# A change to a kernel

A Trainium2 kernel in raw Bass. Each change is traced through the code before it is run; then its result is given, and at the end why.

## The inputs

The reference program's inputs, by name, type and shape:

~~~text
x: float32 [32, 128, 512]
ctx_2048: float32 [32, 128, 512]
mask_BxS2_bk0: bool [32, 128]
L0_attn_wq: float32 [512, 512]
L0_attn_wk: float32 [512, 512]
L0_attn_wv: float32 [512, 512]
L0_attn_wout: float32 [512, 512]
L0_attn_lambda_q1: float32 [64]
L0_attn_lambda_q2: float32 [64]
L0_attn_lambda_k1: float32 [64]
L0_attn_lambda_k2: float32 [64]
L0_attn_subln_weight: float32 [128]
L0_ffn_gate_weight: float32 [128, 512]
L0_ffn_gate_up_proj: float32 [48, 384, 512]
L0_ffn_down_proj: float32 [48, 512, 192]
L0_ffn_old_to_new: int32 [128]
~~~

## The kernel

This version passes the check below. Parts that the changes do not touch are left out, as marked.

~~~python
import math
from contextlib import ExitStack
import numpy as np
import concourse.bass as bass
from concourse import mybir
FP32 = mybir.dt.float32
FP32R = mybir.dt.float32r
BF16 = mybir.dt.bfloat16
I32 = mybir.dt.int32
U8 = mybir.dt.uint8
ALU = mybir.AluOpType
ACT = mybir.ActivationFunctionType
AX = mybir.AxisListType
P = 128
NB = 32
DM = 512
KC = DM // P
NH2 = 8
HALF = 64
NF = HALF // 2
H = NH2 // 2
M = 128
NEXP = 128
E = 48
INTER = 192
CAP = 192
HS = CAP // 2
T = NB * P
EPS = 1e-5
INV_SCALING = float(P) ** 0.5
XSCALE = float(DM) ** -0.5
LAMBDA_INIT = 0.8 - 0.6 * math.exp(-0.3 * 12)
BIG = 1e30
TOKEN = DM + E
ROW = TOKEN + 1
SLOTS = CAP * E
SPARE = 2 * P
class Batch:
    def __init__(self, pair, off, limit):
        self.pair, self.off, self.limit = pair, off, limit
        self.parity = off % 2
        self.half = pair + off // 2
        self.index = 2 * pair + off
    def exists(self):
        return not isinstance(self.pair, int) or 0 <= self.index < self.limit
    def first(self):
        return isinstance(self.pair, int) and self.index == 0
    def is_(self, n):
        return isinstance(self.pair, int) and self.index == n
    def back(self, n):
        return Batch(self.pair, self.off - n, self.limit)
    def next(self):
        return Batch(self.pair, self.off + 1, self.limit)
class Steps:
    def __init__(self, sem, names):
        self.sem, self.names = sem, names.split()
    def after(self, b, name):
        return len(self.names) * b.index + self.names.index(name) + 1
def moved(b, per_batch):
    return b.half * (16 * per_batch) + 16 * per_batch
def decoder_layer(nc, x, ctx_rows, ctx_t, mask, weights, lambdas, subln, gate, gate_up, down_proj,
                  old_to_new, cos_sin, out):
    records = nc.dram_tensor("slot_records", (SLOTS, ROW), FP32, kind="Internal").ap()
    stack = ExitStack()
    with stack:
        def sb(name, shape, dt=FP32):
            return stack.enter_context(nc.sbuf_tensor(name, shape, dt))
        def sem(name):
            return stack.enter_context(nc.semaphore(name))
        w_raw = sb("w_raw", [P, 2, KC, DM])
        w_high = sb("w_high", [P, 4, KC, DM], FP32R)
        w_low = sb("w_low", [P, 4, KC, DM], FP32R)
        W_Q, W_K, W_V, W_OUT = range(4)
# ... lines 74 to 110 left out
        v_sb = sb("v_sb", [P, 2, DM])
        neg_max = sb("neg_max", [P, 2, H])
        neg_max_s = sb("neg_max_s", [P, 2, H])
        probs = sb("probs", [P, 2, H, P])
# ... lines 115 to 150 left out
        row = sb("row", [P, 2, ROW])
        xn3_t = sb("xn3_t", [P, KC, P])
        logits = sb("logits", [P, E])
        top8 = sb("top8", [P, 8])
# ... lines 155 to 157 left out
        lexp = sb("lexp", [P, E])
        lexp_chosen = sb("lexp_chosen", [P, E])
        wsum = sb("wsum", [P, 1])
        winv = sb("winv", [P, 1])
        taken = sb("taken", [P, E])
        pos = sb("pos", [P, E])
        fits = sb("fits", [P, E])
        address = sb("address", [P, E])
        key = sb("key", [P, E])
        slot8 = sb("slot8", [P, 8])
        slot_idx = sb("slot_idx", [P, 2, 8], I32)
        gu_sb = sb("gu_sb", [P, 2, KC, 2 * INTER])
        dn_both = sb("dn_both", [P, 2, 2 * DM])
        dn_sb, dn2_sb = dn_both[:, :, 0:DM], dn_both[0:INTER - P, :, DM:2 * DM]
        assert 2 * (INTER - P) == P
        blank = dn_both[:, :, :].rearrange("p e n -> p (e n)")[:, 0:2 * ROW].rearrange("p (q n) -> p q n", q=2)
        slot_table = sb("slot_table", [P, E * 2], I32)
        scatter_idx = sb("scatter_idx", [P, 2, 2], I32)
        rows = w_raw[:, :, :, :].rearrange("p a c n -> p (a c n)")[:, 0:4 * ROW]\
            .rearrange("p (e h n) -> p e h n", e=2, h=2)
        weight_of = [sb("weight_even", [P, 2]), sb("weight_odd", [P, 2])]
        PART = (P, CAP - P)
        def part(h):
            return slice(h * P, h * P + PART[h])
        def split_buffers(w):
            flat = w[:, :, :, :].rearrange("p m c n -> p (m c n)")
            at = 0
            for parts, *shape in ((P, 2, KC, 2 * INTER), (P, 2, KC, CAP), (P, 2, 1, DM), (P, 2, 1, DM),
                                  (P, 2, 1, CAP), (P, 2, 1, CAP)):
                size = int(np.prod(shape))
                yield flat[0:parts, at:at + size].rearrange("p (e c n) -> p e c n", e=2, c=shape[1])
                at += size
        gu_high, rows_high, dn_high, dn2_both, h1_high, h2_twice = split_buffers(w_high)
        gu_low, rows_low, dn_low, _, h1_low, h2_rest = split_buffers(w_low)
        dn2_high, dn2_low = dn2_both[0:INTER - P], dn2_both[INTER - P:P]
        h2_high, h2_again, h2_low = h2_twice[0:INTER - P], h2_twice[INTER - P:P], h2_rest[0:INTER - P]
        silu1 = sb("silu1", [P, CAP])
        silu2 = sb("silu2", [INTER - P, CAP])
        h1 = sb("h1", [P, CAP])
        h2 = sb("h2", [INTER - P, CAP])
        y = qk_both[:, :].rearrange("p (e h n) -> p e h n", e=2, h=2)
        ps = stack.enter_context(nc.psum_tensor("ps", [P, 8, DM], FP32))
        bank_ta, bank_tb = ps[:, 0, :], ps[:, 1, :]
        banks_qk = ps[:, 2:4, :]
        bank_r = ps[:, 4, :]
        xscore_ps, logit_ps = bank_r[:, 0:M], bank_r[:, M:M + E]
        count_ps = bank_r[:, 2 * M:2 * M + 2 * E]
        bank_o = ps[:, 5, :]
        banks_s = ps[:, 6:8, :]
        bank_v = ps[:, 6, :]
        def blocks(bank):
            return bank.rearrange("p (c n) -> p c n", n=P)
        s_blank = sem("constants_filled")
        s_made = sem("constants_made")
        d_w = [sem(f"weights_loaded{m}") for m in range(4)]
        s_rope = sem("rope_table_loaded")
        s_split_a = sem("weights_high_made")
        s_split_v = sem("weights_low_made")
        s_late = sem("late_weights_loaded")
        once = Batch(0, 0, 1)
        setup_v = Steps(sem("setup_by_vector"), "prod sum old new gap lambda gate absent")
        setup_t = Steps(sem("setup_by_tensor"), "gate")
        setup_a = Steps(sem("setup_by_scalar"), "exp")
# ... lines 221 to 238 left out
        att_t = Steps(sem("attend_tensor"), "scores diffT pv")
        hds_t = Steps(sem("heads_tensor"), "headsT")
        hds_a = Steps(sem("heads_scalar"), "headsT high")
        att_o = Steps(sem("attend_tensor_project"), "proj")
        att_a = Steps(sem("attend_scalar"), "exp diffT square")
        att_v = Steps(sem("attend_vector"), "max negmax inv coef weighted diff sqmean heads")
        att_l = Steps(sem("attend_vector_low"), "low")
        att_p = Steps(sem("attend_pool"), "rstd")
        crs_v = Steps(sem("cross_vector"), "x1 stats aggr eps normed kept score max shifted")
        crs_b = Steps(sem("cross_vector_bias"), "bias")
        crs_p = Steps(sem("cross_pool"), "rstd")
        crs_t = Steps(sem("cross_tensor"), "xT scores probsT readout")
        crs_a = Steps(sem("cross_scalar"), "xT exp probsT")
        out_v = Steps(sem("readout_vector"), "inv coef x2 stats aggr eps normed")
        out_p = Steps(sem("readout_pool"), "rstd")
        rte_t = Steps(sem("route_tensor"), "xT logits counts")
        rte_a = Steps(sem("route_scalar"), "xT exp")
        rte_v = Steps(sem("route_vector"), "logits top8 rest chosen negmax pos taken")
        slt_v = Steps(sem("slots_vector"), "wsum winv fits weights addr key slot8 slots token")
        d_gu = [sem("gate_up_loaded0"), sem("gate_up_loaded1")]
        d_dn = [sem("down_loaded0"), sem("down_loaded1")]
        d_rows = [sem("rows_loaded0"), sem("rows_loaded1")]
        d_add = [sem("outputs_added0"), sem("outputs_added1")]
        gup_t = Steps(sem("gate_up_tensor"), "first second")
        gup_a = Steps(sem("gate_up_scalar"), "silu1 silu2 high1 high2 again")
        gup_v = Steps(sem("gate_up_vector"), "h1 h2 low1 low2")
        wgu_a = Steps(sem("gate_up_weights_scalar"), "high")
        wgu_v = Steps(sem("gate_up_weights_vector"), "low")
        wdn_a = Steps(sem("down_weights_scalar"), "high high2")
        wdn_v = Steps(sem("down_weights_vector"), "low low2")
        ffn_t = Steps(sem("rows_tensor"), "rowsT0 rowsT1")
        ffn_a = Steps(sem("rows_scalar"), "high0 high1")
        ffn_v = Steps(sem("rows_vector"), "low0 low1")
        ffn_w = Steps(sem("rows_vector_kept"), "tokens weight")
        dwn_t = Steps(sem("down_tensor"), "y0 y1")
        dwn_i = Steps(sem("down_vector_index"), "index")
        dwn_v = Steps(sem("down_vector"), "y1")
        dwn_a = Steps(sem("down_scalar"), "y0")
        def raw(m):
            if m == 2:
                return gu_sb[:, :, :, :].rearrange("p e c n -> p (e c n)")[:, 0:KC * DM]\
                    .rearrange("p (c n) -> p c n", c=KC)
            return w_raw[:, m % 3, :, :]
        block = stack.enter_context(nc.Block())
        SKEW = {"norm": 0, "project": 1, "attend": 2, "cross": 3, "route": 4, "slots": 5}
        PAIRS, FIRST, LAST = (NB + 6) // 2, 4, NB // 2 - 1
        def turns(eng, turn, after_first=None):
            def trip(pair):
                for j in range(2):
                    turn({k: Batch(pair, j - s, NB) for k, s in SKEW.items()})
                    if after_first and isinstance(pair, int) and 2 * pair + j == 0:
                        after_first()
            for pair in range(FIRST):
                trip(pair)
            with eng.Fori(FIRST, LAST) as pair:
                trip(pair)
            for pair in range(LAST, PAIRS):
                trip(pair)
        ESKEW = {"gather": 0, "turn": 1, "up": 2, "down": 3}
        EPAIRS, EFIRST, ELAST = (E + 4) // 2, 3, E // 2
        def expert_turns(eng, turn):
            def trip(pair):
                for j in range(2):
                    turn({k: Batch(pair, j - s, E) for k, s in ESKEW.items()})
            for pair in range(EFIRST):
                trip(pair)
            with eng.Fori(EFIRST, ELAST) as pair:
                trip(pair)
            for pair in range(ELAST, EPAIRS):
                trip(pair)
        LOW_PIECES, HIGH_PIECES = 4, 2
        s_paced = {nc.vector.engine: sem("vector_paced"), nc.gpsimd.engine: sem("pool_paced"),
                   nc.scalar.engine: sem("scalar_paced")}
        def settled(eng):
            eng.sem_inc(s_paced[eng.engine], 1)
        @block.sync
        def _(sp):
            def load_first():
                for m in range(3):
                    sp.dma_start(raw(m), weights[m * P:(m + 1) * P, :, :]).then_inc(d_w[m], 16)
                    if m == 0:
                        sp.dma_start(rope_tab[:, :, :], cos_sin).then_inc(s_rope, 16)
                load_x(Batch(0, 1, NB))
            def load_late():
                for n in range(4):
                    sp.dma_start(lam_in[:, n, :], lambdas[n].partition_broadcast(P)).then_inc(s_late, 16)
                sp.dma_start(subln_sb[:, :], subln.rearrange("(p o) -> p o", o=1)).then_inc(s_late, 16)
                sp.dma_start(o2n_i[:, :], old_to_new.rearrange("(p o) -> p o", o=1)).then_inc(s_late, 16)
                sp.dma_start(gate_sb[:, :], gate).then_inc(s_late, 16)
                sp.dma_start(mask_sb[:, :], mask.partition_broadcast(P)).then_inc(s_late, 16)
                sp.wait_ge(s_split_v, 1)
                sp.dma_start(raw(3), weights[3 * P:4 * P, :, :]).then_inc(d_w[3], 16)
            def load_gate_up(e):
                if e.back(2).exists():
                    sp.wait_ge(wgu_v.sem, wgu_v.after(e.back(2), "low"))
                sp.dma_start(gu_sb[:, e.parity, :, :], gate_up[bass.ds(e.index * P, P), :, :])\
                  .then_inc(d_gu[e.parity], 16)
            def load_down(e):
                if e.back(2).exists():
                    sp.wait_ge(wdn_v.sem, wdn_v.after(e.back(2), "low2"))
                sp.dma_start(dn_sb[:, e.parity, :], down_proj[bass.ds(e.index * INTER, P), :])\
                  .then_inc(d_dn[e.parity], 16)
                sp.dma_start(dn2_sb[:, e.parity, :], down_proj[bass.ds(e.index * INTER + P, INTER - P), :])\
                  .then_inc(d_dn[e.parity], 16)
            def load_rows(e):
                if e.back(2).exists():
                    sp.wait_ge(ffn_t.sem, ffn_t.after(e.back(2), "rowsT1"))
                    sp.wait_ge(ffn_w.sem, ffn_w.after(e.back(2), "weight"))
                sp.dma_start(rows[:, e.parity, 0, :], records[bass.ds(e.index * CAP, P), :])\
                  .then_inc(d_rows[e.parity], 16)
                sp.dma_start(rows[0:PART[1], e.parity, 1, :], records[bass.ds(e.index * CAP + P, PART[1]), :])\
                  .then_inc(d_rows[e.parity], 16)
            def load_experts():
                sp.wait_ge(s_split_v, 3)
                sp.wait_ge(s_spare, 16)
                sp.wait_ge(s_empty, 16 * LOW_PIECES)
                sp.wait_ge(s_empty_high, 16 * HIGH_PIECES)
                for off in range(2):
                    load_gate_up(Batch(0, off, E))
                    load_down(Batch(0, off, E))
            by_rank = records.rearrange("(e r) n -> r e n", r=CAP)
            def fill_low(g):
                n = E // LOW_PIECES
                sp.wait_ge(s_blank_rec, 1)
                sp.dma_start(by_rank[0:P, g * n:(g + 1) * n, :], blank[:, 0:1, :].to_broadcast([P, n, ROW]))\
                  .then_inc(s_empty, 16)
            def fill_high(g):
                n = E // HIGH_PIECES
                source = blank[g * (CAP - P):(g + 1) * (CAP - P), 1:2, :]
                sp.dma_start(by_rank[P:CAP, g * n:(g + 1) * n, :],
                             source.to_broadcast([CAP - P, n, ROW])).then_inc(s_empty_high, 16)
            def load_x(n):
                if n.back(2).exists():
                    sp.wait_ge(ln1_a.sem, ln1_a.after(n.back(2), "normed"))
                sp.dma_start(x_ln[:, n.parity, :], x[bass.ds(n.index * P, P), :])\
                  .then_inc(d_xln[n.parity], 16)
# ... lines 375 to 425 left out
        def _(pool):
# ... lines 427 to 448 left out
            def turn(b):
                n, p, a, c, o, s = (b[k] for k in ("norm", "project", "attend", "cross", "route", "slots"))
                def scatter(*ks):
                    for k in ks:
                        pool.indirect_dma_start(
                            out=records,
                            out_offset=bass.IndirectOffsetOnAxis(ap=slot_idx[:, s.parity, k:k + 1], axis=0),
                            in_=row[:, s.parity, :], in_offset=None,
                            bounds_check=SLOTS - 1, oob_is_err=False)\
                            .then_inc(d_last[k] if s.is_(NB - 1) else d_slot[s.parity], 16)
                def scale(steps, ready, b_, rstd, mv):
                    if b_.exists():
                        pool.wait_ge(ready.sem, ready.after(b_, "eps"))
                        pool.tensor_tensor(rstd[:, :], mv[:, 1:2], neg_half[:, 0:1], ALU.pow).then_inc(steps.sem, 1)
                def scatter_ready():
                    pool.wait_ge(slt_v.sem, slt_v.after(s, "token"))
                    settled(pool)
# ... lines 466 to 497 left out
                if p.exists():
# ... lines 499 to 501 left out
                    pool.tensor_tensor(qk_rot[:, 0:NH2, 1, :], qk_cos[:, 0:NH2, 1, :], qk_sin[:, 0:NH2, 0, :],
                                       ALU.add).then_inc(rope_p.sem, 1)
                if early:
                    scatter(4, 5)
# ... lines 506 to 516 left out
            def expert_turn(b):
                d = b["down"]
                if d.exists():
# ... lines 520 to 525 left out
                    for h in range(2):
                        pool.indirect_dma_start(
# ... lines 528 to 530 left out
                            bounds_check=T + SPARE - 1, oob_is_err=True,
                            compute_op=ALU.add).then_inc(d_add[d.parity], 16)
            for par in range(2):
                pool.wait_ge(d_x2[par], 16 * NB // 2)
            expert_turns(pool, expert_turn)
        @block.scalar
        def _(act):
            def copy(dst, src, steps, scale=None):
                if scale is None:
                    act.activation(dst, src, ACT.Copy).then_inc(steps.sem, 1)
                else:
                    act.activation(dst, src, ACT.Copy, scale=scale).then_inc(steps.sem, 1)
            def split(m):
                act.wait_ge(d_w[m], 16)
                act.activation(w_high[:, m, :, :], raw(m), ACT.Copy).then_inc(s_split_a, 1)
            def turn(b):
                n, p, a, c, r = (b[k] for k in ("norm", "project", "attend", "cross", "route"))
# ... lines 548 to 565 left out
                if a.exists():
# ... lines 567 to 569 left out
                    for s in range(2):
                        for h in range(H):
                            last = act.activation(probs[:, s, h, :], blocks(banks_s[:, s, :])[:, h, :], ACT.Exp,
                                                  bias=neg_max_s[:, s, h:h + 1], scale=INV_SCALING,
                                                  accum_out=prob_sum[:, s, h:h + 1])
                    last.then_inc(att_a.sem, 1)
                if r.exists():
                    act.wait_ge(rte_t.sem, rte_t.after(r, "xT"))
# ... lines 578 to 596 left out
                if a.exists():
# ... lines 598 to 600 left out
                    for h in range(H):
                        last = act.activation(squares[:, h, :], blocks(bank_o)[:, h, :], ACT.Square,
                                              accum_out=sq_sum[:, h:h + 1])
                    last.then_inc(att_a.sem, 1)
                if c.exists():
                    act.wait_ge(crs_t.sem, crs_t.after(c, "probsT"))
                    copy(xprobs_t[:, :], bank_ta[:, 0:P], crs_a)
                if p.exists():
                    act.wait_ge(prj_t.sem, prj_t.after(p, "v"))
                    if p.back(2).exists():
                        act.wait_ge(att_t.sem, att_t.after(p.back(2), "pv"))
                    copy(v_sb[:, p.parity, :], bank_v, prj_a)
                if p.exists():
                    act.wait_ge(prj_t.sem, prj_t.after(p, "qT"))
                    if p.back(1).exists():
                        act.wait_ge(att_t.sem, att_t.after(p.back(1), "scores"))
                    copy(q_t[:, :, :], blocks(bank_tb), prj_a)
                    act.wait_ge(prj_t.sem, prj_t.after(p, "kT"))
                    copy(k_t[:, :, :], blocks(bank_ta), prj_a)
                if r.exists():
                    act.wait_ge(rte_v.sem, rte_v.after(r, "negmax"))
                    if r.back(1).exists():
                        act.wait_ge(slt_v.sem, slt_v.after(r.back(1), "wsum"))
                    act.activation(lexp[:, :], logits[:, :], ACT.Exp, bias=lneg_max[:, :])\
                        .then_inc(rte_a.sem, 1)
                if p.first():
                    act.wait_ge(s_late, 16 * 8)
                    act.wait_ge(setup_v.sem, setup_v.after(once, "sum"))
                    act.activation(lam_exp[:, :], lam_sum[:, :], ACT.Exp).then_inc(setup_a.sem, 1)
                if a.first():
                    split(3)
            split(0)
            turns(act, turn)
            def expert_turn(b):
                t, u, d = b["turn"], b["up"], b["down"]
                if t.exists():
                    act.wait_ge(d_gu[t.parity], moved(t, 1))
                    if t.back(2).exists():
                        act.wait_ge(gup_t.sem, gup_t.after(t.back(2), "second"))
                    copy(gu_high[:, t.parity, :, :], gu_sb[:, t.parity, :, :], wgu_a)
                if u.exists():
                    act.wait_ge(gup_t.sem, gup_t.after(u, "first"))
                    if u.back(1).exists():
                        act.wait_ge(gup_v.sem, gup_v.after(u.back(1), "h2"))
                    act.activation(silu1[:, :], ps[:, 2, 0:CAP], ACT.Silu).then_inc(gup_a.sem, 1)
                    act.wait_ge(gup_t.sem, gup_t.after(u, "second"))
                    act.activation(silu2[:, :], ps[0:INTER - P, 3, 0:CAP], ACT.Silu).then_inc(gup_a.sem, 1)
                if t.exists():
                    for h in range(2):
                        act.wait_ge(ffn_t.sem, ffn_t.after(t, f"rowsT{h}"))
                        if t.back(2).exists():
                            act.wait_ge(gup_t.sem, gup_t.after(t.back(2), "second"))
                        copy(rows_high[:, t.parity, :, part(h)],
                             ps[:, h, 0:KC * PART[h]].rearrange("p (c n) -> p c n", c=KC), ffn_a)
                if u.exists():
                    if u.back(2).exists():
                        act.wait_ge(dwn_t.sem, dwn_t.after(u.back(2), "y1"))
                    for h, dst, name in ((h1, h1_high, "h1"), (h2, h2_high, "h2")):
                        act.wait_ge(gup_v.sem, gup_v.after(u, name))
                        copy(dst[:, u.parity, 0, :], h[:, :], gup_a)
                    copy(h2_again[:, u.parity, 0, :], h2[:, :], gup_a)
                if d.exists():
                    act.wait_ge(dwn_t.sem, dwn_t.after(d, "y0"))
                    act.wait_ge(ffn_w.sem, ffn_w.after(d, "weight"))
                    if d.back(2).exists():
                        act.wait_ge(d_add[d.back(2).parity], moved(d.back(2), 2))
                    copy(y[:, d.parity, 0, :], ps[:, 4, :], dwn_a, scale=weight_of[d.parity][:, 0:1])
                if u.exists():
                    act.wait_ge(d_dn[u.parity], moved(u, 2))
                    if u.back(2).exists():
                        act.wait_ge(dwn_t.sem, dwn_t.after(u.back(2), "y1"))
                    copy(dn_high[:, u.parity, 0, :], dn_sb[:, u.parity, :], wdn_a)
                    copy(dn2_high[:, u.parity, 0, :], dn2_sb[:, u.parity, :], wdn_a)
            expert_turns(act, expert_turn)
        @block.vector
        def _(dve):
            def split(m):
                dve.wait_ge(s_split_a, m + 1)
                dve.tensor_tensor(w_low[:, m, :, :], raw(m), w_high[:, m, :, :].bitcast(FP32), ALU.subtract)\
                    .then_inc(s_split_v, 1)
            def setup_attention():
                dve.wait_ge(s_late, 16 * 8)
                dve.tensor_tensor(lam_prod[:, :, :], lam_in[:, 0:2, :], lam_in[:, 2:4, :], ALU.mult)\
                    .then_inc(setup_v.sem, 1)
                dve.wait_ge(setup_v.sem, setup_v.after(once, "prod"))
# ... lines 686 to 697 left out
            def setup_router():
                dve.memset(taken[:, :], 0.0)
                dve.wait_ge(setup_t.sem, setup_t.after(once, "gate"))
                dve.tensor_copy(gate_new[:, :, :], ps[:, 7, 0:KC * E]
                                .rearrange("p (c e) -> p c e", c=KC)).then_inc(setup_v.sem, 1)
                dve.tensor_scalar(absent_bias[:, :], ps[:, 7, KC * E:(KC + 1) * E], -1.0, BIG,
                                  ALU.add, ALU.mult).then_inc(setup_v.sem, 1)
                dve.wait_ge(setup_v.sem, setup_v.after(once, "absent"))
            def turn(b):
                n, p, a, c, r, s = (b[k] for k in ("norm", "project", "attend", "cross", "route", "slots"))
                def sum_of_chosen():
                    dve.wait_ge(rte_a.sem, rte_a.after(s, "exp"))
                    dve.scalar_tensor_tensor(lexp_chosen[:, :], lexp[:, :], 1.0, chosen[:, :],
                                             ALU.mult, ALU.mult, accum_out=wsum[:, :]).then_inc(slt_v.sem, 1)
                def fit():
                    dve.wait_ge(slt_v.sem, slt_v.after(s, "wsum"))
                    dve.reciprocal(winv[:, :], wsum[:, :]).then_inc(slt_v.sem, 1)
                    dve.scalar_tensor_tensor(fits[:, :], pos[:, :], float(CAP), chosen[:, :],
                                             ALU.is_lt, ALU.mult).then_inc(slt_v.sem, 1)
                def weigh():
                    dve.wait_ge(slt_v.sem, slt_v.after(s, "winv"))
                    dve.tensor_scalar(row[:, s.parity, DM:TOKEN], lexp_chosen[:, :], winv[:, :], None,
                                      ALU.mult).then_inc(slt_v.sem, 1)
                    dve.tensor_tensor(address[:, :], slot_base[:, :], pos[:, :], ALU.subtract).then_inc(slt_v.sem, 1)
                def make_key():
                    dve.wait_ge(slt_v.sem, slt_v.after(s, "addr"))
                    dve.tensor_tensor(key[:, :], address[:, :], fits[:, :], ALU.mult).then_inc(slt_v.sem, 1)
                def take_top():
                    dve.wait_ge(slt_v.sem, slt_v.after(s, "key"))
                    settled(dve)
                    dve.max(slot8[:, :], key[:, :]).then_inc(slt_v.sem, 1)
                def make_index():
                    dve.wait_ge(slt_v.sem, slt_v.after(s, "slot8"))
                    if s.back(2).exists():
                        dve.wait_ge(d_slot[s.back(2).parity], moved(s.back(2), 8))
                    dve.tensor_scalar(slot_idx[:, s.parity, :], slot8[:, :], -1.0, float(SLOTS),
                                      ALU.mult, ALU.add).then_inc(slt_v.sem, 1)
                def give_token():
                    dve.tensor_scalar_add(row[:, s.parity, TOKEN:ROW].bitcast(I32),
                                          token_ids[:, bass.ds(s.index, 1)], 0.0).then_inc(slt_v.sem, 1)
# ... lines 738 to 751 left out
                if r.exists():
                    dve.wait_ge(out_v.sem, out_v.after(r, "inv"))
                    dve.tensor_scalar(xcoef[:, :], xneg_max[:, :], BIG, xinv[:, :],
                                      ALU.is_lt, ALU.mult).then_inc(out_v.sem, 1)
                if s.exists() and not s_first:
                    fit()
                if r.exists():
# ... lines 759 to 762 left out
                    dve.scalar_tensor_tensor(x2[:, r.parity, :], bank_r, xcoef[:, :], x1[:, r.parity, :],
                                             ALU.mult, ALU.add).then_inc(out_v.sem, 1)
                if s.exists() and not s_first:
                    weigh()
# ... lines 767 to 806 left out
                if r.exists():
# ... lines 808 to 810 left out
                    dve.tensor_scalar(row[:, r.parity, 0:DM], x2[:, r.parity, :], mv3[:, 0:1], rstd3[:, :],
                                      ALU.subtract, ALU.mult).then_inc(out_v.sem, 1)
                if n.exists():
                    dve.wait_ge(d_xln[n.parity], moved(n, 1))
# ... lines 815 to 839 left out
                if n.exists():
                    dve.wait_ge(ln1_p.sem, ln1_p.after(n, "rstd"))
                    dve.scalar_tensor_tensor(shift1[:, :], mv1[:, 0:1], -1.0, rstd1[:, :],
                                             ALU.mult, ALU.mult).then_inc(ln1.sem, 1)
                if c.exists():
                    dve.wait_ge(crs_v.sem, crs_v.after(c, "stats"))
# ... lines 846 to 856 left out
                if c.exists():
                    if c.back(1).exists():
                        dve.wait_ge(crs_v.sem, crs_v.after(c.back(1), "score"))
                    dve.tensor_scalar(mask_bias[:, :], mask_row, -1.0, BIG, ALU.add, ALU.mult).then_inc(crs_b.sem, 1)
                    dve.wait_ge(crs_p.sem, crs_p.after(c, "rstd"))
                    if c.back(1).exists():
                        dve.wait_ge(crs_t.sem, crs_t.after(c.back(1), "xT"))
                    dve.tensor_scalar(xn2[:, :], x1[:, c.parity, :], mv2[:, 0:1], rstd2[:, :],
                                      ALU.subtract, ALU.mult).then_inc(crs_v.sem, 1)
                if a.exists():
                    dve.wait_ge(att_v.sem, att_v.after(a, "weighted"))
                    if a.back(1).exists():
                        dve.wait_ge(att_t.sem, att_t.after(a.back(1), "diffT"))
                    for h in range(H):
                        last = dve.scalar_tensor_tensor(diff[:, h, :], probs[:, 0, h, :], coef[:, 0, h:h + 1],
                                                        weighted[:, h, :], ALU.mult, ALU.add)
                    last.then_inc(att_v.sem, 1)
                def rotary(buf, i):
                    qk = banks_qk.rearrange("p a (g f) -> p (a g) f", f=NF)
                    dve.tensor_tensor(
                        buf[:, :, :, :].rearrange("p g r f -> p (g r) f"), qk,
                        rope_tab[:, i:i + 1, :].to_broadcast([P, 4 * NH2, NF]), ALU.mult).then_inc(rope.sem, 1)
                if p.first():
                    dve.wait_ge(s_rope, 16)
# ... lines 881 to 886 left out
                if r.exists():
# ... lines 888 to 890 left out
                    if r.back(1).exists():
                        dve.wait_ge(rte_a.sem, rte_a.after(r.back(1), "exp"))
                    dve.tensor_tensor(logits[:, :], logit_ps, absent_bias[:, :], ALU.add).then_inc(rte_v.sem, 1)
                if c.exists():
                    dve.wait_ge(crs_t.sem, crs_t.after(c, "scores"))
                    dve.tensor_tensor(xscore_kept[:, :], xscore_ps, mask_row, ALU.mult).then_inc(crs_v.sem, 1)
                if r.exists():
                    dve.wait_ge(rte_v.sem, rte_v.after(r, "logits"))
# ... lines 899 to 931 left out
                if r.exists():
                    dve.wait_ge(rte_t.sem, rte_t.after(r, "counts"))
                    dve.tensor_tensor(pos[:, :], count_ps[:, 0:E], taken[:, :], ALU.add).then_inc(rte_v.sem, 1)
                    dve.wait_ge(rte_v.sem, rte_v.after(r, "pos"))
                    dve.tensor_tensor(taken[:, :], count_ps[:, E:2 * E], taken[:, :], ALU.add).then_inc(rte_v.sem, 1)
                if a.exists():
                    dve.wait_ge(att_a.sem, att_a.after(a, "square"))
                    dve.tensor_scalar(sq_mean[:, :], sq_sum[:, :], 1.0 / P, EPS, ALU.mult, ALU.add)\
                        .then_inc(att_v.sem, 1)
                if a.exists():
# ... lines 942 to 944 left out
                    dve.tensor_tensor(heads[:, :, :], blocks(bank_o),
                                      rstd_h[:, :].unsqueeze(2).to_broadcast([P, H, P]), ALU.mult)\
                                          .then_inc(att_v.sem, 1)
                if p.first():
                    setup_attention()
                if a.first():
                    split(3)
                if c.first():
                    setup_router()
            turns(dve, turn, lambda: split(0))
            def left_by(dst, src, high):
                return dve.tensor_tensor(dst, src, high.bitcast(FP32), ALU.subtract)
            def expert_turn(b):
                t, u, d = b["turn"], b["up"], b["down"]
                if t.exists():
                    dve.wait_ge(wgu_a.sem, wgu_a.after(t, "high"))
                    if t.back(2).exists():
                        dve.wait_ge(gup_t.sem, gup_t.after(t.back(2), "second"))
                    left_by(gu_low[:, t.parity, :, :], gu_sb[:, t.parity, :, :],
                            gu_high[:, t.parity, :, :]).then_inc(wgu_v.sem, 1)
                if d.exists():
                    dve.wait_ge(ffn_w.sem, ffn_w.after(d, "tokens"))
                    if d.back(2).exists():
                        dve.wait_ge(d_add[d.back(2).parity], moved(d.back(2), 2))
                    dve.tensor_scalar_add(scatter_idx[:, d.parity, :],
                                          slot_table[:, bass.ds(2 * d.index, 2)], 0.0).then_inc(dwn_i.sem, 1)
                if u.exists():
                    dve.wait_ge(gup_a.sem, gup_a.after(u, "silu1"))
                    if u.back(1).exists():
                        dve.wait_ge(gup_v.sem, gup_v.after(u.back(1), "low2"))
                        dve.wait_ge(gup_a.sem, gup_a.after(u.back(1), "again"))
                    dve.tensor_tensor(h1[:, :], silu1[:, :], ps[:, 2, CAP:2 * CAP], ALU.mult).then_inc(gup_v.sem, 1)
                    dve.wait_ge(gup_a.sem, gup_a.after(u, "silu2"))
                    dve.tensor_tensor(h2[:, :], silu2[:, :], ps[INTER - P:P, 3, 0:CAP], ALU.mult)\
                        .then_inc(gup_v.sem, 1)
                if t.exists():
                    for h in range(2):
                        dve.wait_ge(ffn_a.sem, ffn_a.after(t, f"high{h}"))
                        if t.back(2).exists():
                            dve.wait_ge(gup_t.sem, gup_t.after(t.back(2), "second"))
                        left_by(rows_low[:, t.parity, :, part(h)],
                                ps[:, h, 0:KC * PART[h]].rearrange("p (c n) -> p c n", c=KC),
                                rows_high[:, t.parity, :, part(h)]).then_inc(ffn_v.sem, 1)
                if u.exists():
                    if u.back(2).exists():
                        dve.wait_ge(dwn_t.sem, dwn_t.after(u.back(2), "y1"))
                    dve.wait_ge(gup_a.sem, gup_a.after(u, "high1"))
                    left_by(h1_low[:, u.parity, 0, :], h1[:, :], h1_high[:, u.parity, 0, :]).then_inc(gup_v.sem, 1)
                    dve.wait_ge(gup_a.sem, gup_a.after(u, "high2"))
                    if u.first():
                        dve.memset(h2_rest[INTER - P:P].bitcast(FP32), 0.0)
                    left_by(h2_low[:, u.parity, 0, :], h2[:, :], h2_high[:, u.parity, 0, :]).then_inc(gup_v.sem, 1)
                if d.exists():
                    dve.wait_ge(dwn_t.sem, dwn_t.after(d, "y1"))
                    dve.wait_ge(ffn_w.sem, ffn_w.after(d, "weight"))
                    dve.tensor_scalar(y[0:PART[1], d.parity, 1, :], ps[0:PART[1], 5, :],
                                      weight_of[d.parity][0:PART[1], 1:2], None, ALU.mult).then_inc(dwn_v.sem, 1)
                if u.exists():
                    dve.wait_ge(wdn_a.sem, wdn_a.after(u, "high"))
                    left_by(dn_low[:, u.parity, 0, :], dn_sb[:, u.parity, :], dn_high[:, u.parity, 0, :])\
                        .then_inc(wdn_v.sem, 1)
                    dve.wait_ge(wdn_a.sem, wdn_a.after(u, "high2"))
                    left_by(dn2_low[:, u.parity, 0, :], dn2_sb[:, u.parity, :],
                            dn2_high[:, u.parity, 0, :]).then_inc(wdn_v.sem, 1)
# ... lines 1009 to 1022 left out
        def _(pe):
            def gate_columns():
                pe.wait_ge(setup_v.sem, setup_v.after(once, "new"))
                for c in range(KC):
                    pe.matmul(ps[:, 7, c * E:(c + 1) * E], gate_sb[:, c * P:(c + 1) * P], is_new[:, :],
                              start=True, stop=True)
                pe.matmul(ps[:, 7, KC * E:(KC + 1) * E], ones[:, :], is_new[:, :],
                          start=True, stop=True).then_inc(setup_t.sem, 1)
            def transpose4(bank, src):
                for c in range(KC):
                    last = pe.transpose(blocks(bank)[:, c, :], src(c), ident[:, :])
                return last
            def product(dst, left, right, n=KC):
                for c in range(n):
                    last = pe.matmul(dst, left(c), right(c), start=(c == 0), stop=(c == n - 1))
                return last
            def product_r(dst, high, low, m, first):
                if first:
                    pe.wait_ge(s_split_v, m + 1)
                parts = [(high, w_high), (high, w_low), (low, w_high)]
                for n, (left, right) in enumerate(parts):
                    for c in range(KC):
                        last = pe.matmul(dst, left[:, c, :], right[:, m, c, :], start=(n == 0 and c == 0),
                                         stop=(n == 2 and c == KC - 1))
                    yield last
            def turn(b):
# ... lines 1049 to 1056 left out
                if a.exists():
# ... lines 1058 to 1061 left out
                    for h in range(H):
                        for s in range(2):
                            half = slice(s * HALF, (s + 1) * HALF)
                            last = pe.matmul(blocks(banks_s[:, s, :])[:, h, :], q_t[half, h, :], k_t[half, h, :],
                                             start=True, stop=True)
                    last.then_inc(att_t.sem, 1)
                if c.exists():
                    pe.wait_ge(att_v.sem, att_v.after(c, "heads"))
# ... lines 1070 to 1094 left out
                if p.exists():
                    *_, last = product_r(banks_qk[:, 1, :], xn1_high, xn1_low, W_K, p.first())
                    last.then_inc(prj_t.sem, 1)
                if r.exists():
                    pe.wait_ge(rte_a.sem, rte_a.after(r, "xT"))
# ... lines 1100 to 1123 left out
                if a.exists():
# ... lines 1125 to 1127 left out
                    for h in range(H):
                        last = pe.matmul(blocks(bank_o)[:, h, :], diff_t[:, h, :],
                                         v_sb[:, a.parity, h * P:(h + 1) * P], start=True, stop=True)
                    last.then_inc(att_t.sem, 1)
                if p.exists():
                    next(v).then_inc(prj_t.sem, 1)
# ... lines 1134 to 1147 left out
                        pe.wait_ge(att_a.sem, att_a.after(a, "diffT"))
                    rot = qk_rot[:, :, :, :].rearrange("p g r f -> p (g r f)")
                    transpose4(bank_tb, lambda k: rot[:, k * P:(k + 1) * P]).then_inc(prj_t.sem, 1)
                    pe.wait_ge(rope.sem, rope.after(p, "imag_k"))
                    if c.exists():
                        pe.wait_ge(crs_a.sem, crs_a.after(c, "probsT"))
                    transpose4(bank_ta, lambda k: rot[:, DM + k * P:DM + (k + 1) * P]).then_inc(prj_t.sem, 1)
                if c.exists():
                    pe.wait_ge(crs_a.sem, crs_a.after(c, "probsT"))
                    if r.exists():
                        pe.wait_ge(rte_v.sem, rte_v.after(r, "taken"))
                    pe.matmul(bank_r, xprobs_t[:, :], ctx_sb[:, c.parity, :], start=True, stop=True)\
                        .then_inc(crs_t.sem, 1)
                if c.first():
                    if a.exists():
                        pe.wait_ge(att_a.sem, att_a.after(a, "exp"))
                    gate_columns()
            turns(pe, turn)
            def expert_turn(b):
                t, u, d = b["turn"], b["up"], b["down"]
                if u.exists():
                    pe.wait_ge(wgu_v.sem, wgu_v.after(u, "low"))
                    pe.wait_ge(ffn_v.sem, ffn_v.after(u, "low1"))
                    if u.back(1).exists():
                        pe.wait_ge(gup_v.sem, gup_v.after(u.back(1), "h2"))
                    def gate_up_block(dst, m):
                        cols = slice(m * P, (m + 1) * P)
                        pairs = [(gu_high, rows_high), (gu_high, rows_low), (gu_low, rows_high)]
                        for n, (left, right) in enumerate(pairs):
                            for k in range(KC):
                                last = pe.matmul(dst, left[:, u.parity, k, cols], right[:, u.parity, k, :],
                                                 start=(n == 0 and k == 0), stop=(n == 2 and k == KC - 1))
                        return last
                    for m in range(2):
                        last = gate_up_block(ps[:, 2, m * CAP:(m + 1) * CAP], m)
                    last.then_inc(gup_t.sem, 1)
                    gate_up_block(ps[:, 3, 0:CAP], 2).then_inc(gup_t.sem, 1)
                if t.exists():
                    pe.wait_ge(d_rows[t.parity], moved(t, 2))
                    if t.back(1).exists():
                        pe.wait_ge(ffn_v.sem, ffn_v.after(t.back(1), "low1"))
                    for h in range(2):
                        for c in range(KC):
                            n = PART[h]
                            last = pe.transpose(ps[:, h, c * n:(c + 1) * n], rows[0:n, t.parity, h, c * P:(c + 1) * P],
                                                ident[0:n, 0:n])
                        last.then_inc(ffn_t.sem, 1)
                if d.exists():
                    pe.wait_ge(wdn_v.sem, wdn_v.after(d, "low2"))
                    pe.wait_ge(gup_v.sem, gup_v.after(d, "low2"))
                    pe.wait_ge(gup_a.sem, gup_a.after(d, "again"))
                    for h in range(2):
                        if h == 0:
                            if d.back(1).exists():
                                pe.wait_ge(dwn_a.sem, dwn_a.after(d.back(1), "y0"))
                        else:
                            if d.back(1).exists():
                                pe.wait_ge(dwn_v.sem, dwn_v.after(d.back(1), "y1"))
                        dst = ps[0:PART[h], 4 + h, :]
                        pairs = [(h1_high, dn_high, P), (h1_high, dn_low, P), (h1_low, dn_high, P),
                                 (h2_twice, dn2_both, P), (h2_rest, dn2_both, P)]
                        for i, (left, right, n) in enumerate(pairs):
                            last = pe.matmul(dst, left[0:n, d.parity, 0, part(h)], right[0:n, d.parity, 0, :],
                                             start=(i == 0), stop=(i == len(pairs) - 1))
                        last.then_inc(dwn_t.sem, 1)
            expert_turns(pe, expert_turn)
def kernel(x, ctx_2048, mask_BxS2_bk0, L0_attn_wq, L0_attn_wk, L0_attn_wv, L0_attn_wout, L0_attn_lambda_q1,
# ... lines 1215 to 1219 left out
    def chunked(w):
        return w.T.reshape(w.shape[1] // P, P, w.shape[0]).transpose(1, 0, 2)
    def halves(w):
        return w.reshape(NH2, NF, 2, DM).transpose(0, 2, 1, 3).reshape(DM, DM)
# ... lines 1224 to 1250 left out
    ap = {k: nc.dram_tensor(f"in_{k}", v.shape, mybir.dt.from_np(v.dtype), kind="ExternalInput").ap()
          for k, v in arrays.items()}
    out = nc.dram_tensor("layer_out", (T + SPARE, DM), FP32, kind="ExternalOutput").ap()
# ... lines 1254 to 1258 left out
~~~

## The check

Each version is built for the chip and then run in the instruction-level simulator with its race detector on. The run must end, and the outputs must be finite and agree with the reference within bounds. A version can fail by a data race, a semaphore race, a deadlock, NaN or inf, wrong values, a read of memory that it has not written, or a refusal by the build. The simulator fills memory that was never written with NaN and refuses most reads of bytes that still belong to an earlier tile.

## Change 1, to the kernel above

~~~diff
--- before.py
+++ after.py
@@ -179,20 +179,24 @@
         PART = (P, CAP - P)
         def part(h):
             return slice(h * P, h * P + PART[h])
-        def split_buffers(w):
+        def split_buffers(w, *shapes):
             flat = w[:, :, :, :].rearrange("p m c n -> p (m c n)")
             at = 0
-            for parts, *shape in ((P, 2, KC, 2 * INTER), (P, 2, KC, CAP), (P, 2, 1, DM), (P, 2, 1, DM),
-                                  (P, 2, 1, CAP), (P, 2, 1, CAP)):
+            for shape in shapes:
                 size = int(np.prod(shape))
-                yield flat[0:parts, at:at + size].rearrange("p (e c n) -> p e c n", e=2, c=shape[1])
+                yield flat[:, at:at + size].rearrange("p (e c n) -> p e c n", e=2, c=shape[1])
                 at += size
-        gu_high, rows_high, dn_high, dn2_both, h1_high, h2_twice = split_buffers(w_high)
-        gu_low, rows_low, dn_low, _, h1_low, h2_rest = split_buffers(w_low)
+        gu_high, rows_both, dn_high, dn2_both = split_buffers(
+            w_high, (2, KC, 2 * INTER), (2, KC, 2 * CAP), (2, 1, DM), (2, 1, DM))
+        gu_low, dn_low, h1_high, h2_twice, h1_low, h2_rest = split_buffers(
+            w_low, (2, KC, 2 * INTER), (2, 1, DM), (2, 1, CAP), (2, 1, CAP), (2, 1, CAP), (2, 1, CAP))
+        rows_high, rows_low = rows_both[:, :, :, 0:CAP], rows_both[:, :, :, CAP:2 * CAP]
         dn2_high, dn2_low = dn2_both[0:INTER - P], dn2_both[INTER - P:P]
         h2_high, h2_again, h2_low = h2_twice[0:INTER - P], h2_twice[INTER - P:P], h2_rest[0:INTER - P]
         silu1 = sb("silu1", [P, CAP])
         silu2 = sb("silu2", [INTER - P, CAP])
+        gu_part = sb("gu_part", [P, 3, CAP])
+        gu_sum = sb("gu_sum", [P, 3, CAP])
         h1 = sb("h1", [P, CAP])
         h2 = sb("h2", [INTER - P, CAP])
         y = qk_both[:, :].rearrange("p (e h n) -> p e h n", e=2, h=2)
@@ -260,8 +264,8 @@
         d_rows = [sem("rows_loaded0"), sem("rows_loaded1")]
         d_add = [sem("outputs_added0"), sem("outputs_added1")]
         gup_t = Steps(sem("gate_up_tensor"), "first second")
-        gup_a = Steps(sem("gate_up_scalar"), "silu1 silu2 high1 high2 again")
-        gup_v = Steps(sem("gate_up_vector"), "h1 h2 low1 low2")
+        gup_a = Steps(sem("gate_up_scalar"), "part1 part2 silu1 silu2 high1 high2 again")
+        gup_v = Steps(sem("gate_up_vector"), "sum1 sum2 h1 h2 low1 low2")
         wgu_a = Steps(sem("gate_up_weights_scalar"), "high")
         wgu_v = Steps(sem("gate_up_weights_vector"), "low")
         wdn_a = Steps(sem("down_weights_scalar"), "high high2")
@@ -641,10 +645,14 @@
                 if u.exists():
                     act.wait_ge(gup_t.sem, gup_t.after(u, "first"))
                     if u.back(1).exists():
-                        act.wait_ge(gup_v.sem, gup_v.after(u.back(1), "h2"))
-                    act.activation(silu1[:, :], ps[:, 2, 0:CAP], ACT.Silu).then_inc(gup_a.sem, 1)
+                        act.wait_ge(gup_v.sem, gup_v.after(u.back(1), "sum2"))
+                    copy(gu_part[:, 0:2, :], ps[:, 2:4, CAP:2 * CAP], gup_a)
                     act.wait_ge(gup_t.sem, gup_t.after(u, "second"))
-                    act.activation(silu2[:, :], ps[0:INTER - P, 3, 0:CAP], ACT.Silu).then_inc(gup_a.sem, 1)
+                    copy(gu_part[:, 2, :], ps[:, 6, CAP:2 * CAP], gup_a)
+                    act.wait_ge(gup_v.sem, gup_v.after(u, "sum1"))
+                    act.activation(silu1[:, :], gu_sum[:, 0, :], ACT.Silu).then_inc(gup_a.sem, 1)
+                    act.wait_ge(gup_v.sem, gup_v.after(u, "sum2"))
+                    act.activation(silu2[:, :], gu_sum[0:INTER - P, 2, :], ACT.Silu).then_inc(gup_a.sem, 1)
                 if t.exists():
                     for h in range(2):
                         act.wait_ge(ffn_t.sem, ffn_t.after(t, f"rowsT{h}"))
@@ -969,13 +977,22 @@
                     dve.tensor_scalar_add(scatter_idx[:, d.parity, :],
                                           slot_table[:, bass.ds(2 * d.index, 2)], 0.0).then_inc(dwn_i.sem, 1)
                 if u.exists():
+                    dve.wait_ge(gup_a.sem, gup_a.after(u, "part1"))
+                    if u.back(1).exists():
+                        dve.wait_ge(gup_v.sem, gup_v.after(u.back(1), "h2"))
+                        dve.wait_ge(gup_a.sem, gup_a.after(u.back(1), "silu2"))
+                    dve.tensor_tensor(gu_sum[:, 0:2, :], ps[:, 2:4, 0:CAP], gu_part[:, 0:2, :], ALU.add)\
+                        .then_inc(gup_v.sem, 1)
+                    dve.wait_ge(gup_a.sem, gup_a.after(u, "part2"))
+                    dve.tensor_tensor(gu_sum[:, 2, :], ps[:, 6, 0:CAP], gu_part[:, 2, :], ALU.add)\
+                        .then_inc(gup_v.sem, 1)
                     dve.wait_ge(gup_a.sem, gup_a.after(u, "silu1"))
                     if u.back(1).exists():
                         dve.wait_ge(gup_v.sem, gup_v.after(u.back(1), "low2"))
                         dve.wait_ge(gup_a.sem, gup_a.after(u.back(1), "again"))
-                    dve.tensor_tensor(h1[:, :], silu1[:, :], ps[:, 2, CAP:2 * CAP], ALU.mult).then_inc(gup_v.sem, 1)
+                    dve.tensor_tensor(h1[:, :], silu1[:, :], gu_sum[:, 1, :], ALU.mult).then_inc(gup_v.sem, 1)
                     dve.wait_ge(gup_a.sem, gup_a.after(u, "silu2"))
-                    dve.tensor_tensor(h2[:, :], silu2[:, :], ps[INTER - P:P, 3, 0:CAP], ALU.mult)\
+                    dve.tensor_tensor(h2[:, :], silu2[:, :], gu_sum[INTER - P:P, 2, :], ALU.mult)\
                         .then_inc(gup_v.sem, 1)
                 if t.exists():
                     for h in range(2):
@@ -1169,19 +1186,20 @@
                     pe.wait_ge(wgu_v.sem, wgu_v.after(u, "low"))
                     pe.wait_ge(ffn_v.sem, ffn_v.after(u, "low1"))
                     if u.back(1).exists():
-                        pe.wait_ge(gup_v.sem, gup_v.after(u.back(1), "h2"))
-                    def gate_up_block(dst, m):
+                        pe.wait_ge(gup_v.sem, gup_v.after(u.back(1), "sum2"))
+                    def gate_up_block(bank, m):
                         cols = slice(m * P, (m + 1) * P)
-                        pairs = [(gu_high, rows_high), (gu_high, rows_low), (gu_low, rows_high)]
-                        for n, (left, right) in enumerate(pairs):
-                            for k in range(KC):
-                                last = pe.matmul(dst, left[:, u.parity, k, cols], right[:, u.parity, k, :],
-                                                 start=(n == 0 and k == 0), stop=(n == 2 and k == KC - 1))
+                        for k in range(KC):
+                            pe.matmul(bank[:, 0:2 * CAP], gu_high[:, u.parity, k, cols], rows_both[:, u.parity, k, :],
+                                      start=(k == 0), stop=False)
+                        for k in range(KC):
+                            last = pe.matmul(bank[:, CAP:2 * CAP], gu_low[:, u.parity, k, cols],
+                                             rows_high[:, u.parity, k, :], start=False, stop=(k == KC - 1))
                         return last
                     for m in range(2):
-                        last = gate_up_block(ps[:, 2, m * CAP:(m + 1) * CAP], m)
+                        last = gate_up_block(ps[:, 2 + m, :], m)
                     last.then_inc(gup_t.sem, 1)
-                    gate_up_block(ps[:, 3, 0:CAP], 2).then_inc(gup_t.sem, 1)
+                    gate_up_block(ps[:, 6, :], 2).then_inc(gup_t.sem, 1)
                 if t.exists():
                     pe.wait_ge(d_rows[t.parity], moved(t, 2))
                     if t.back(1).exists():
~~~

### Trace

1. The diff, hunk by hunk.
 - `split_buffers` takes shapes per call. `w_high` now holds gu_high, rows_both, dn_high and dn2_both. `w_low` holds gu_low, dn_low, h1_high, h2_twice, h1_low and h2_rest. rows_high and rows_low become column halves of rows_both.
 - New SBUF tensors `gu_part` and `gu_sum`, each [P, 3, CAP] fp32.
 - `gup_a` gains "part1 part2" and `gup_v` gains "sum1 sum2".
 - Scalar copies PSUM banks 2, 3 and 6, columns 192:384, into gu_part. Both Silu reads move from PSUM to gu_sum.
 - Vector adds PSUM columns 0:192 to gu_part, giving gu_sum. The h1 and h2 products read gu_sum instead of PSUM.
 - Tensor waits on "sum2" instead of "h2". Each gate-up block gets its own bank (2, 3, 6), with a 384-wide product and then a 192-wide one.

2. Do the buffers still fit their parents? `w_high` has 4*4*512 = 8192 elements per partition. The new shapes take 2*4*384 = 3072, 2*4*384 = 3072, 1024 and 1024, which is exactly 8192. In `w_low` they take 3072 + 1024 + 4*384 = 5632. Both fit without overlap. Each rearrange keeps n innermost, so `rows_both[:, u.parity, k, :]` is 384 contiguous elements.

3. Is any buffer now read under a name nobody writes? rows_high is written by the scalar copy and rows_low by `left_by`, both through slices of rows_both. h1_high and h2_twice are written by the scalar copies of h1, h2 and again. The zero half of h2_rest is still filled by `dve.memset(h2_rest[INTER - P:P]...)` at u = 0, covering both parities. dn2_both has high and low halves written under "high2" and "low2". Every name has its writer, and the down product waits for `wdn_v` low2, `gup_v` low2 and `gup_a` again.

4. Space: the growth is 2*3*192*4 = 4608 bytes per partition. Several allocations are left out (74 to 110 and 115 to 150), so the total cannot be formed.

5. Does the product compute the same value? For m = 0, the start=True matmul at k = 0 clears the bank's bits and writes columns 0:384. k = 1..3 accumulate there. Then `gu_low` by rows_high goes to 192:384 with start=False, where the bits are set, so it adds. Columns 0:192 hold high*high; columns 192:384 hold high*low + low*high. Their sum is the old three-term result. 384 fp32 is 1536 bytes, inside one bank. Columns 0:192 never see stop=True; the PSUM page says `last_mm` has no observable effect, so the value is not touched by that.

6. Are banks 2, 3 and 6 free between trips? At trip u, tensor signals "first" after banks 2 and 3 and "second" after bank 6. Scalar reads banks 2:4 only after "first", while tensor may be writing bank 6, a different bank. Vector reads 2:4 after "part1", at which time scalar is at bank 6 or beyond. Vector reads bank 6 after "part2". Tensor at u+1 waits for `gup_v.after(u.back(1), "sum2")`, and sum2 follows both scalar copies through "part2". The PSUM page's bank collision rule is respected here. Other expert uses are banks 0, 1, 4 and 5. Bank 6's attention-phase readers include the Exp of batch 31 and the v copy. Some of the tensor waits behind them are in left-out lines, but the projected heads and all routing of batch 31 come after them.

7. Semaphore counts. For u = 0, `gup_a` runs part1 = 1, part2 = 2, silu1 = 3, silu2 = 4, high1 = 5, high2 = 6, again = 7. Scalar's program issues exactly that order, seven per expert. `gup_v` runs sum1 = 1, sum2 = 2, h1 = 3, h2 = 4, low1 = 5, low2 = 6, again in issue order. For u = 1 they start at 8 and 7; for u = 47 sum2 is 6*47 + 2 = 284. No count is skewed.

8. Can the new handshakes deadlock? Scalar issues part1 and part2 before waiting for sum1. Vector waits for part1, then part2, then silu1. Scalar's silu1 needs only sum1, and silu2 only sum2. The chain is acyclic. Vector's prior work in that trip waits for `wgu_a` high, which scalar issues earlier.

9. Scratch reuse. gu_part at u+1 is overwritten after `sum2` of u, its last reader. gu_sum at u+1 is overwritten after h2 and silu2 of u, both awaited. The removed scalar wait on h2 of u-1 protected silu1 and silu2. Scalar now waits for sum1 of u before writing silu1, and vector issued sum1 only after waiting for h2 of u-1, so the order survives through that wait. h1's read of gu_sum written by sum1 on the same queue is covered by "silu1", which follows sum1; h2's read of row 2 is covered by "silu2", which follows sum2.

10. Are the moved operands legal? The adds take one PSUM tensor and one SBUF tensor, both from partition 0, within the one-PSUM-input rule. The h1 product reads silu1 and gu_sum[:, 1, :], both SBUF from partition 0. The Silu for h2 has a single tensor input at partition 0.

11. The h2 product remains: `dve.tensor_tensor(h2[:, :], silu2[:, :], gu_sum[INTER - P:P, 2, :], ALU.mult)`. INTER - P is 64, so the second input covers partitions 64 to 127. `silu2` is [64, CAP] and starts at partition 0. Before the change the second input was `ps[INTER - P:P, 3, 0:CAP]`, a PSUM operand, so only one input was in SBUF. Now both are SBUF tensors, starting at partitions 0 and 64, quadrants 0 and 2. The Trainium skill's "VectorE: DVE Perf Modes" page says that the compiler back end compares the start partitions of the SBUF inputs of `tensor_tensor` and refuses the instruction with NCC_IBIR297 when they differ. The values would be right: rows 64:128 of block 2 are the up half matching gate rows 0:64. The form of the instruction is the fault, and it appears at every expert trip, the first included.

12. Could the same instruction show another way? The same page describes a possible hang when a later vector instruction shares the second read's quadrant with no wait or held instruction between. That concerns the chip, and it comes after the build.

13. Weighing: layout, arithmetic, banks, counts and reuse all close. The one fault is the h2 product with SBUF inputs at partitions 0 and 64, independent of schedule and met before anything executes. The forecast is a refusal by the build; the remaining doubt is whether the check's builder applies that rule.

Verdict before the run: the build refuses it (chance of passing: 6 in 100).

### Result

The version failed with a data race.

~~~text
RaceCondition: Serialization hazard (Vector (DVE) instruction with SBUF inputs in different quadrants then Vector (DVE) read through the second SBUF read interface): the earlier instruction is DVE instruction #1751 and engine DVE is only synchronized with DVE instructions through #1750 when the current instruction issues; the earlier instruction's two SBUF tensor inputs start in different quadrants (groups of 32 partitions), the current one has two SBUF tensor inputs or may run in a two-port perf mode (trn2: and reads a quadrant of the earlier one's second input), and the engine does not wait until it is empty before any instruction after the earlier one, the current one included: it can hang.
Earlier instruction:
I-3907 : DVE TensorTensor wait:S[gate_up_scalar]>=4 out=[dt.float32@h2_set:[[192, 64], [1, 192]]] in=[dt.float32@silu2_set:[[192, 64], [1, 192]], dt.float32@gu_sum_set+37248:[[576, 64], [1, 192]]] op=AluOpType.mult  update:S[gate_up_vector]++1
Current instruction:
I-3913 : DVE TensorTensor wait:S[gate_up_scalar]>=5 out=[dt.float32r@w_low_set+4864:[[8192, 128], [1, 192]]] in=[dt.float32@h1_set:[[192, 128], [1, 192]], dt.float32@w_low_set+4096:[[8192, 128], [1, 192]]] op=AluOpType.subtract  update:S[gate_up_vector]++1
~~~

## Trying a fix

Step 11 found it: I-3907 is the `h2` product, and `gu_sum_set+37248` is 64 * 576 + 384, partition 64, row 2; silu2 starts at 0. I-3913, `left_by(h1_low...)`, follows exposed. A repair can put both inputs in one quadrant; `silu2` can move without another copy.

~~~diff
--- before.py
+++ after.py
@@ -195,5 +195,5 @@
         h2_high, h2_again, h2_low = h2_twice[0:INTER - P], h2_twice[INTER - P:P], h2_rest[0:INTER - P]
         silu1 = sb("silu1", [P, CAP])
-        silu2 = sb("silu2", [INTER - P, CAP])
+        silu2 = sb("silu2", [P, CAP])
         gu_part = sb("gu_part", [P, 3, CAP])
         gu_sum = sb("gu_sum", [P, 3, CAP])
@@ -653,5 +653,5 @@
                     act.activation(silu1[:, :], gu_sum[:, 0, :], ACT.Silu).then_inc(gup_a.sem, 1)
                     act.wait_ge(gup_v.sem, gup_v.after(u, "sum2"))
-                    act.activation(silu2[:, :], gu_sum[0:INTER - P, 2, :], ACT.Silu).then_inc(gup_a.sem, 1)
+                    act.activation(silu2[INTER - P:P, :], gu_sum[0:INTER - P, 2, :], ACT.Silu).then_inc(gup_a.sem, 1)
                 if t.exists():
                     for h in range(2):
@@ -993,5 +993,5 @@
                     dve.tensor_tensor(h1[:, :], silu1[:, :], gu_sum[:, 1, :], ALU.mult).then_inc(gup_v.sem, 1)
                     dve.wait_ge(gup_a.sem, gup_a.after(u, "silu2"))
-                    dve.tensor_tensor(h2[:, :], silu2[:, :], gu_sum[INTER - P:P, 2, :], ALU.mult)\
+                    dve.tensor_tensor(h2[:, :], silu2[INTER - P:P, :], gu_sum[INTER - P:P, 2, :], ALU.mult)\
                         .then_inc(gup_v.sem, 1)
                 if t.exists():
~~~

Both inputs of the `h2` product now start at partition 64, so it no longer exposes the `h1_low` subtraction. The Silu moves 64 rows to partitions 64 to 127, as the scalar copy into `h2_again` already does. `silu2` keeps its 768 bytes per partition, and its lower half is never read. No wait or count changes. The remaining risk is a fault later in the run, since the first one stopped it at expert 0. Chance of passing: 88 in 100.

The patched version passed the check.

The run confirms that the race message is gone and that the change passes with both inputs of the `h2` product at partition 64, on every expert; the patched version was not run on a chip. The patch cures the fault: the product no longer has SBUF inputs in different quadrants. It adds no wait or instruction, gives up no part of the change, and leaves only the lower half of `silu2` unused.

## Why change 1 failed

The rule is the trn2 hang clause of the Trainium skill's "VectorE: DVE Perf Modes" page. A VectorE instruction whose two SBUF tensor inputs start in different quadrants can hang with a later one that reads, through the second SBUF read interface, a quadrant of its second input, if no wait on the first and no explicit DRAIN comes between and neither the later one nor any instruction between is held. Before the change the product's second input was in PSUM, so the clause did not apply. A chip could hang by it (not run).

The trace in hindsight. Step 11 found the faulty instruction but assumed that the build in this check applies the compiler back end's NCC_IBIR297 rule. The version built and ran, so step 13's "met before anything executes" is false. The reported hazard also needs a later instruction that reads, through the second SBUF read interface, a quadrant of the product's second input, with no wait on the `h2` product, no explicit DRAIN and no held instruction between.

Step 12 then closed the true mechanism with "That concerns the chip, and it comes after the build", without looking for the later instruction. The printed code gives it: after the `h2` product come the `rows_low` subtractions with one SBUF input, then `dve.wait_ge(gup_a.sem, gup_a.after(u, "high1"))` and the `h1_low` subtraction with two. Of Vector's steps in this trip, scalar's copy for "high1" waits only for "h1", so no wait covers the `h2` product, and every start partition from there up to and including that subtraction is 0, as are those of `silu2` and `h2`, so nothing is held. That walk would have favoured a race reported in the run over a refusal by the build.

Steps 2, 4 and 7 hold in their counts. The patched version bears out the rest of the change: once the two inputs shared a quadrant, no other fault showed.

To carry over. When a change leaves a VectorE instruction with two SBUF tensor inputs, compare their start quadrants. If they differ, walk through the later VectorE instructions that have two SBUF tensor inputs or may run in a 2-port perf mode. The walk ends at a wait on the first instruction, an explicit DRAIN or a held instruction; one met before that which reads a quadrant of the first one's second input through the second SBUF read interface is the hazard. Do not stop at a back-end refusal.
